# A change to a kernel

A Trainium2 kernel in Tile for eight cores. Each change is traced through the code before it is run; then its result is given, and at the end why.

## The inputs

From the reference program:

~~~python
kernel_name = 'mk_adaln_ffn_d2_seqx_r8_3965dc'
~~~

The reference program's inputs, by name, type and shape, before any split over the cores:

~~~text
x: bfloat16 [8, 128, 128]
cond_8: bfloat16 [8, 8]
L0_cond_W_base: bfloat16 [128, 128]
L0_cond_b_base: bfloat16 [128]
L0_cond_As: bfloat16 [8, 16, 128]
L0_cond_Bs: bfloat16 [8, 128, 16]
L0_ffn_router_w: bfloat16 [8, 128]
L0_ffn_w1: bfloat16 [8, 512, 128]
L0_ffn_b1: bfloat16 [8, 512]
L0_ffn_w2: bfloat16 [8, 128, 512]
L0_ffn_b2: bfloat16 [8, 128]
L1_cond_W_up: bfloat16 [8, 256, 128]
L1_cond_b_up: bfloat16 [8, 256]
L1_cond_W_gate: bfloat16 [8, 256, 128]
L1_cond_b_gate: bfloat16 [8, 256]
L1_cond_W_down: bfloat16 [8, 128, 256]
L1_cond_b_down: bfloat16 [8, 128]
L1_ffn_Wg: bfloat16 [128, 8]
L1_ffn_W1: bfloat16 [8, 128, 512]
L1_ffn_b1: bfloat16 [8, 512]
L1_ffn_W2: bfloat16 [8, 512, 128]
L1_ffn_b2: bfloat16 [8, 128]
~~~

## The kernel

This version passes the check below.

~~~python
import concourse.bass as bass
from concourse import mybir
from concourse.masks import make_identity
A = mybir.ActivationFunctionType
O = mybir.AluOpType
BF = mybir.dt.bfloat16
F32 = mybir.dt.float32
ALL8 = ("core_a", "core_b", "hbm")
GROUPS = [list(range(8))]
def input_shard_spec():
    return {"x": (ALL8, None, None), "cond_8": (ALL8, None)}
def kernel(tc, ins, outs):
    nc = tc.nc
    out = outs[0]
    ins = {k: v[tuple(slice(None) for _ in v.shape)] for k, v in ins.items()}
    with tc.sbuf_pool(name="sb", bufs=1) as P:
        def sb(name, shape, dt=BF):
            return P.tile(shape, dt, name=name)
        x_tc = sb("x_tc", [128, 128])
        wbase = sb("wbase", [128, 128])
        as_n = sb("as_n", [128, 128])
        bs_n = sb("bs_n", [128, 8, 16])
        w_er = sb("w_er", [128, 1])
        condr = sb("condr", [1, 8])
        bbase = sb("bbase", [1, 128])
        rw_n = sb("rw_n", [8, 128])
        b1r = sb("b1r", [8, 512])
        b2r = sb("b2r", [8, 128])
        w1n = [sb(f"w1n{e}", [128, 4, 128]) for e in range(8)]
        w2n = [sb(f"w2n{e}", [128, 512]) for e in range(8)]
        wu_n = sb("wu_n", [128, 2, 128])
        wg_n = sb("wg_n", [128, 2, 128])
        wd_n = sb("wd_n", [128, 256])
        bu_r = sb("bu_r", [1, 256])
        bg_r = sb("bg_r", [1, 256])
        bd_r = sb("bd_r", [1, 128])
        wgs = sb("wgs", [128, 8])
        B1r = sb("B1r", [8, 512])
        B2r = sb("B2r", [8, 128])
        W1 = [sb(f"W1_{q}", [128, 2, 512]) for q in range(4)]
        W2 = [sb(f"W2_{q}", [128, 2, 4, 128]) for q in range(4)]
        nc.sync.dma_start(out=condr[:], in_=ins["cond_8"])
        nc.scalar.dma_start(out=bs_n[:], in_=ins["L0_cond_Bs"].rearrange("e o r -> o e r"))
        nc.sync.dma_start(out=x_tc[:], in_=ins["x"][0])
        nc.scalar.dma_start(out=wbase[:], in_=ins["L0_cond_W_base"])
        nc.sync.dma_start(out=as_n[:], in_=ins["L0_cond_As"].rearrange("e r c -> (e r) c"))
        nc.gpsimd.dma_start(out=w_er[:], in_=ins["cond_8"][0].unsqueeze(1).to_broadcast([8, 16]))
        nc.gpsimd.dma_start(out=bbase[:], in_=ins["L0_cond_b_base"].unsqueeze(0))
        nc.gpsimd.dma_start(out=rw_n[:], in_=ins["L0_ffn_router_w"])
        nc.gpsimd.dma_start(out=b1r[:], in_=ins["L0_ffn_b1"])
        nc.gpsimd.dma_start(out=b2r[:], in_=ins["L0_ffn_b2"])
        for e in range(8):
            nc.sync.dma_start(out=w1n[e][:], in_=ins["L0_ffn_w1"][e].rearrange("(p j) c -> p j c", j=4))
            nc.sync.dma_start(out=w2n[e][:], in_=ins["L0_ffn_w2"][e])
        cmax = sb("cmax", [1, 8], F32)
        cidx = sb("cidx", [1, 8], mybir.dt.uint32)
        nc.vector.max(cmax[:], condr[:])
        nc.vector.max_index(cidx[:], cmax[:], condr[:])
        ei = nc.sync.value_load(cidx[0:1, 0:1], min_val=0, max_val=7)
        nc.sync.dma_start(out=wu_n[:], in_=ins["L1_cond_W_up"][bass.ds(ei, 1)].rearrange("a (p j) d -> p (a j) d", j=2))
        nc.sync.dma_start(out=wg_n[:], in_=ins["L1_cond_W_gate"][bass.ds(ei, 1)].rearrange("a (p j) d -> p (a j) d", j=2))
        nc.sync.dma_start(out=wd_n[:], in_=ins["L1_cond_W_down"][bass.ds(ei, 1)].rearrange("a d h -> d (a h)"))
        nc.sync.dma_start(out=bu_r[:], in_=ins["L1_cond_b_up"][bass.ds(ei, 1)])
        nc.sync.dma_start(out=bg_r[:], in_=ins["L1_cond_b_gate"][bass.ds(ei, 1)])
        nc.sync.dma_start(out=bd_r[:], in_=ins["L1_cond_b_down"][bass.ds(ei, 1)])
        nc.sync.dma_start(out=wgs[:], in_=ins["L1_ffn_Wg"])
        nc.sync.dma_start(out=B1r[:], in_=ins["L1_ffn_b1"])
        nc.sync.dma_start(out=B2r[:], in_=ins["L1_ffn_b2"])
        for q in range(4):
            nc.sync.dma_start(out=W1[q][:], in_=ins["L1_ffn_W1"][2 * q:2 * q + 2].rearrange("e h f -> h e f"))
            nc.sync.dma_start(out=W2[q][:], in_=ins["L1_ffn_W2"][2 * q:2 * q + 2].rearrange("e (p j) h -> p e j h", j=4))
        idf = sb("idf", [128, 128], F32)
        idb = sb("idb", [128, 128])
        sel = sb("sel", [40, 8, 128])
        ones = sb("ones", [1, 128])
        LT = sb("LT", [128, 128])
        wdg = sb("wdg", [128, 2, 40], F32)
        wgd = sb("wgd", [128, 40])
        make_identity(nc, idf[:])
        nc.vector.tensor_copy(idb[:], idf[:])
        nc.vector.memset(ones[:], 1.0)
        nc.vector.memset(sel[:], 0.0)
        nc.vector.tensor_copy(sel[0:8], idf[0:8, 0:8].unsqueeze(2).to_broadcast([8, 8, 128]))
        nc.vector.tensor_copy(sel[32:40], idf[32:40, 32:40].unsqueeze(2).to_broadcast([8, 8, 128]))
        nc.gpsimd.memset(LT[:], 0.0)
        nc.gpsimd.memset(wdg[:], 0.0)
        nc.gpsimd.memset(wgd[:], 0.0)
        bsT = sb("bsT", [128, 128])
        weh = sb("weh", [128, 128])
        wel = sb("wel", [128, 128])
        xT = sb("xT", [128, 128])
        xch = sb("xch", [128, 128])
        xcl = sb("xcl", [128, 128])
        rwT = sb("rwT", [128, 8])
        b1c = sb("b1c", [128, 4, 8], F32)
        wT = [sb(f"wT{e}", [128, 8, 128]) for e in range(8)]
        acc = sb("acc", [128, 128], F32)
        g = sb("g", [128, 8], F32)
        gb = sb("gb", [128, 8])
        gT = sb("gT", [8, 128])
        x1h = sb("x1h", [128, 128])
        x1l = sb("x1l", [128, 128])
        wuT = sb("wuT", [128, 6, 128])
        bdc = sb("bdc", [128, 1])
        with tc.psum_pool(name="p0", bufs=2) as Q, tc.sbuf_pool(name="s0", bufs=2) as S:
            pt = Q.tile([128, 1024], BF, name="pt", tag="tp")
            nc.tensor.transpose(pt[:, 0:128], bs_n[:].rearrange("o e r -> o (e r)"), idb[:])
            nc.tensor.transpose(pt[:, 128:256], x_tc[:], idb[:])
            nc.tensor.transpose(pt[:, 256:264], rw_n[:], idb[0:8, 0:8])
            for j in range(4):
                nc.tensor.transpose(pt[:, 264 + 8 * j:272 + 8 * j], b1r[:, j::4], idb[0:8, 0:8])
            nc.vector.tensor_scalar(bsT[:], pt[:, 0:128], w_er[:, 0:1], 2.0, O.mult, O.mult)
            nc.vector.tensor_copy(xT[:], pt[:, 128:256])
            nc.vector.tensor_copy(rwT[:], pt[:, 256:264])
            nc.vector.tensor_copy(b1c[:], pt[:, 264:296].rearrange("p (j e) -> p j e", j=4))
            pw = Q.tile([128, 128], F32, name="pw", tag="sm")
            nc.tensor.matmul(pw[:], lhsT=wbase[:], rhs=idb[:], start=True, stop=False)
            nc.tensor.matmul(pw[:], lhsT=as_n[:], rhs=bsT[:], start=False, stop=True)
            nc.scalar.activation(weh[:], pw[:], A.Copy)
            nc.vector.tensor_tensor(wel[:], pw[:], weh[:], O.subtract)
            px = Q.tile([128, 128], F32, name="px", tag="sm")
            nc.tensor.matmul(px[:], lhsT=bbase[:], rhs=ones[:], start=True, stop=False)
            nc.tensor.matmul(px[:], lhsT=weh[:], rhs=xT[:], start=False, stop=False)
            nc.tensor.matmul(px[:], lhsT=wel[:], rhs=xT[:], start=False, stop=True)
            nc.scalar.activation(xch[:], px[:], A.Copy)
            nc.vector.tensor_tensor(xcl[:], px[:], xch[:], O.subtract)
            pl = Q.tile([128, 8], F32, name="pl", tag="sm")
            nc.tensor.matmul(pl[:], lhsT=xch[:], rhs=rwT[:], start=True, stop=False)
            nc.tensor.matmul(pl[:], lhsT=xcl[:], rhs=rwT[:], start=False, stop=True)
            lg = sb("lg", [128, 8], F32)
            m8 = sb("m8", [128, 8], F32)
            th = sb("th", [128, 8], F32)
            ee = sb("ee", [128, 8], F32)
            zz = sb("zz", [128, 4], F32)
            nc.vector.tensor_copy(lg[:], pl[:])
            nc.vector.max(m8[:], lg[:])
            nc.vector.tensor_scalar(ee[:], lg[:], m8[:, 0:1], None, O.subtract)
            nc.scalar.activation(th[:], ee[:], A.Tanh, scale=0.5)
            nc.vector.tensor_scalar(ee[:], th[:], -1.0, 1.0, O.mult, O.add)
            nc.vector.reciprocal(ee[:], ee[:])
            nc.vector.scalar_tensor_tensor(ee[:], th[:], 1.0, ee[:], O.add, O.mult, accum_out=zz[:, 0:1])
            nc.vector.scalar_tensor_tensor(ee[:], lg[:], m8[:, 1:2], ee[:], O.is_ge, O.mult, accum_out=zz[:, 1:2])
            nc.vector.scalar_tensor_tensor(zz[:, 2:3], zz[:, 0:1], 1e-9, zz[:, 1:2], O.mult, O.add)
            nc.vector.reciprocal(zz[:, 3:4], zz[:, 2:3])
            nc.vector.tensor_scalar(g[:], ee[:], zz[:, 3:4], None, O.mult)
            nc.vector.tensor_copy(gb[:], g[:])
            pg = Q.tile([8, 128], BF, name="pg", tag="sm")
            nc.tensor.transpose(pg[:], gb[:], idb[:])
            nc.vector.tensor_copy(gT[:], pg[:])
            pa = Q.tile([128, 128], F32, name="pa", tag="sm")
            nc.tensor.matmul(pa[:], lhsT=idb[:], rhs=x_tc[:], start=True, stop=False)
            nc.tensor.matmul(pa[:], lhsT=gT[:], rhs=b2r[:], start=False, stop=True)
            nc.scalar.activation(acc[:], pa[:], A.Copy)
            def transp(e):
                t = Q.tile([128, 8, 128], BF, name="t", tag="tp")
                for j in range(4):
                    nc.tensor.transpose(t[:, j], w1n[e][:, j], idb[:])
                for j in range(4):
                    nc.tensor.transpose(t[:, 4 + j], w2n[e][:, j::4], idb[:])
                nc.vector.tensor_copy(wT[e][:], t[:])
            hts = {}
            def up(e):
                u = Q.tile([128, 4, 128], F32, name="u", tag="up")
                h = S.tile([128, 4, 128], BF, name="h", tag="h")
                for j in range(4):
                    nc.tensor.matmul(u[:, j], lhsT=wT[e][:, j], rhs=xch[:], start=True, stop=True)
                for j in range(4):
                    nc.scalar.activation(h[:, j], u[:, j], A.Relu, bias=b1c[:, j, e:e + 1])
                hts[e] = h
            def down(e):
                y = Q.tile([128, 128], F32, name="y", tag="y")
                h = hts[e]
                for j in range(4):
                    nc.tensor.matmul(y[:], lhsT=h[:, j], rhs=wT[e][:, 4 + j], start=(j == 0), stop=(j == 3))
                nc.vector.scalar_tensor_tensor(acc[:], y[:], g[:, e:e + 1], acc[:], O.mult, O.add)
            transp(0)
            transp(1)
            up(0)
            for e in range(8):
                if e + 2 < 8:
                    transp(e + 2)
                if e + 1 < 8:
                    up(e + 1)
                down(e)
                if e == 5:
                    t = Q.tile([128, 8, 128], BF, name="t", tag="tp")
                    for j in range(2):
                        nc.tensor.transpose(t[:, j], wu_n[:, j], idb[:])
                        nc.tensor.transpose(t[:, 2 + j], wg_n[:, j], idb[:])
                        nc.tensor.transpose(t[:, 4 + j], wd_n[:, j::2], idb[:])
                    nc.vector.tensor_copy(wuT[:], t[:, 0:6])
                    pd = Q.tile([128, 3, 8], F32, name="pd", tag="sm")
                    for j in range(2):
                        nc.tensor.matmul(pd[:, j], lhsT=wd_n[:, j::2], rhs=wgs[:], start=True, stop=True)
                    nc.tensor.matmul(pd[:, 2, 0:1], lhsT=bd_r[:], rhs=ones[:, 0:1], start=True, stop=True)
                    nc.vector.tensor_copy(wdg[:, :, 0:8], pd[:, 0:2])
                    nc.vector.tensor_copy(wdg[:, :, 32:40], pd[:, 0:2])
                    nc.vector.tensor_copy(bdc[:], pd[:, 2, 0:1])
                    nc.vector.tensor_copy(wgd[:, 0:8], wgs[:])
                    nc.vector.tensor_copy(wgd[:, 32:40], wgs[:])
            px1 = Q.tile([128, 128], F32, name="px1", tag="sm")
            nc.tensor.transpose(px1[:], acc[:], idf[:])
            nc.scalar.activation(x1h[:], px1[:], A.Copy)
            nc.vector.tensor_tensor(x1l[:], px1[:], x1h[:], O.subtract)
        sil = sb("sil", [128, 2, 128], F32)
        hid = sb("hid", [128, 2, 128], F32)
        hidb = sb("hidb", [128, 2, 128])
        xc1 = sb("xc1", [128, 128])
        LA = sb("LA", [64, 8, 128])
        sc = sb("sc", [128, 8], F32)
        nsc = sb("nsc", [128, 8], F32)
        G = sb("G", [128, 8], F32)
        cnt = sb("cnt", [128, 8], F32)
        gm = sb("gm", [128, 8], F32)
        ob = sb("ob", [128, 128])
        every = sb("every", [128, 8, 128])
        with tc.psum_pool(name="p1", bufs=2) as Q, tc.sbuf_pool(name="s1", bufs=2) as S:
            pu = Q.tile([128, 2, 512], F32, name="pu", tag="rk")
            pgt = Q.tile([128, 2, 512], F32, name="pgt", tag="rk")
            for j in range(2):
                nc.tensor.matmul(pu[:, j, 0:128], lhsT=bu_r[:, j::2], rhs=ones[:], start=True, stop=False)
                nc.tensor.matmul(pgt[:, j, 0:128], lhsT=bg_r[:, j::2], rhs=ones[:], start=True, stop=False)
            for src, last in ((x1h, False), (x1l, True)):
                for j in range(2):
                    nc.tensor.matmul(pu[:, j, 0:128], lhsT=wuT[:, j], rhs=src[:], start=False, stop=last)
                for j in range(2):
                    nc.tensor.matmul(pgt[:, j, 0:128], lhsT=wuT[:, 2 + j], rhs=src[:], start=False, stop=last)
            nc.scalar.activation(sil[:], pu[:, :, 0:128], A.Silu)
            nc.vector.tensor_tensor(hid[:], sil[:], pgt[:, :, 0:128], O.mult)
            nc.scalar.activation(hidb[:], hid[:], A.Copy)
            ps = Q.tile([40, 128], F32, name="ps", tag="up")
            nc.tensor.matmul(ps[:], lhsT=wgd[:], rhs=bdc[:, 0:1].to_broadcast([128, 128]), start=True, stop=False)
            for j in range(2):
                nc.tensor.matmul(ps[:], lhsT=wdg[:, j], rhs=hid[:, j], start=False, stop=(j == 1))
            pc = Q.tile([128, 128], F32, name="pc", tag="up")
            nc.tensor.matmul(pc[:], lhsT=bd_r[:], rhs=ones[:], start=True, stop=False)
            for j in range(2):
                nc.tensor.matmul(pc[:], lhsT=wuT[:, 4 + j], rhs=hidb[:, j], start=False, stop=(j == 1))
            nc.vector.tensor_copy(LT[0:40], ps[:])
            nc.vector.tensor_tensor(LT[32:40], ps[32:40], LT[32:40], O.subtract)
            with tc.collective(replica_groups=GROUPS, shared_outs=[LA[:]], sems=1) as cc:
                (recv,) = cc.sems
                cc.remote_dma_broadcast_einops(LA[:], LT[0:64], remote_sem=recv, repeat="R p f -> S p R f")
                cc.wait_inc(recv, 16, acquire=[LA[:]])
            nc.scalar.activation(xc1[:], pc[:], A.Copy)
            po = Q.tile([128, 8], F32, name="po", tag="up")
            nc.tensor.matmul(po[:], lhsT=LT[0:40], rhs=sel[:, :, 0], start=True, stop=True)
            nc.vector.tensor_copy(sc[:], po[:])
            nc.vector.tensor_scalar(nsc[:], po[:], -1.0, None, O.mult)
            nc.scalar.activation(G[:], sc[:], A.Tanh, scale=0.5)
            nc.vector.tensor_scalar(G[:], G[:], 0.5, 0.5, O.mult, O.add)
            ys = [Q.tile([128, 4, 128], F32, name=f"ys{i}", tag="y") for i in range(2)]
            hs = {}
            def up1(e):
                u = Q.tile([128, 4, 128], F32, name="u1", tag="up")
                h = S.tile([128, 4, 128], BF, name="h1", tag="h")
                w = W1[e // 2][:, e % 2]
                for j in range(4):
                    nc.tensor.matmul(u[:, j], lhsT=B1r[:, j::4], rhs=sel[0:8, e], start=True, stop=False)
                    nc.tensor.matmul(u[:, j], lhsT=w[:, j::4], rhs=xc1[:], start=False, stop=True)
                nc.scalar.activation(h[:], u[:], A.Gelu)
                hs[e] = h
            def down1(e):
                y = ys[e // 4][:, e % 4]
                w = W2[e // 2][:, e % 2]
                nc.tensor.matmul(y, lhsT=sel[0:8, e], rhs=B2r[:], start=True, stop=False)
                for j in range(4):
                    nc.tensor.matmul(y, lhsT=hs[e][:, j], rhs=w[:, j], start=False, stop=(j == 3))
            for e in range(8):
                up1(e)
                if e:
                    down1(e - 1)
            down1(7)
            for n, e in enumerate(range(8)):
                r = Q.tile([128, 2, 512], F32, name="r", tag="rk")
                for k in range(2):
                    nc.tensor.matmul(r[:, k], lhsT=sel[:, e], rhs=LA[0:40, 4 * k:4 * k + 4].rearrange("p r t -> p (r t)"), start=True, stop=True)
                junk = S.tile([128, 2, 512], BF, name="junk", tag="junk")
                if e % 2 == 0:
                    nc.vector.tensor_scalar(junk[:], r[:], sc[:, e:e + 1], 0.0, O.is_gt, O.add, accum_out=cnt[:, e:e + 1])
                    nc.vector.scalar_tensor_tensor(gm[:, e:e + 1], cnt[:, e:e + 1], 255.5, G[:, e:e + 1], O.is_lt, O.mult)
                else:
                    nc.scalar.activation(junk[:], r[:], A.Sign, bias=nsc[:, e:e + 1], accum_out=cnt[:, e:e + 1])
                    nc.vector.scalar_tensor_tensor(gm[:, e:e + 1], cnt[:, e:e + 1], -512.0, G[:, e:e + 1], O.is_lt, O.mult)
                dst = ob if n == 7 else acc
                nc.vector.scalar_tensor_tensor(dst[:], ys[e // 4][:, e % 4], gm[:, e:e + 1], acc[:], O.mult, O.add)
            with tc.collective(replica_groups=GROUPS, shared_outs=[every[:]], sems=1) as cc:
                (recv,) = cc.sems
                cc.remote_dma_broadcast_einops(every[:], ob[:], remote_sem=recv, repeat="R p f -> S p R f")
                cc.wait_inc(recv, 16, acquire=[every[:]])
            nc.sync.dma_start(out=out.rearrange("r p f -> p r f"), in_=every[:])
~~~

## The check

Each version is built for the chip and then run in the instruction-level simulator with its race detector on. The run must end, and the outputs must be finite and agree with the reference within bounds. A version can fail by a data race, a semaphore race, a deadlock, NaN or inf, wrong values, a read of memory that it has not written, or a refusal by the build. The simulator fills memory that was never written with NaN and refuses most reads of bytes that still belong to an earlier tile. Tile gives a tile its slot at its first write; tiles of one tag take their slots in the order in which the code first writes them, while other ready work may be reordered; a deadlock over slots is found when the kernel is built.

## Change 1, to the kernel above

~~~diff
--- before.py
+++ after.py
@@ -3,6 +3,7 @@
 from concourse.masks import make_identity
 A = mybir.ActivationFunctionType
 O = mybir.AluOpType
+E = mybir.EngineType
 BF = mybir.dt.bfloat16
 F32 = mybir.dt.float32
 ALL8 = ("core_a", "core_b", "hbm")
@@ -13,78 +14,40 @@
     nc = tc.nc
     out = outs[0]
     ins = {k: v[tuple(slice(None) for _ in v.shape)] for k, v in ins.items()}
-    with tc.sbuf_pool(name="sb", bufs=1) as P:
+    with tc.sbuf_pool(name="sb", bufs=1) as P, tc.psum_pool(name="ps", bufs=1) as Q:
         def sb(name, shape, dt=BF):
             return P.tile(shape, dt, name=name)
+        def ps(name, shape, bank, dt=F32):
+            return Q.tile(shape, dt, name=name, offset=2048 * bank)
         x_tc = sb("x_tc", [128, 128])
         wbase = sb("wbase", [128, 128])
         as_n = sb("as_n", [128, 128])
         bs_n = sb("bs_n", [128, 8, 16])
         w_er = sb("w_er", [128, 1])
         condr = sb("condr", [1, 8])
-        bbase = sb("bbase", [1, 128])
-        rw_n = sb("rw_n", [8, 128])
-        b1r = sb("b1r", [8, 512])
-        b2r = sb("b2r", [8, 128])
+        padA = sb("padA", [128, 896])
+        rw_n, b1r, b2r, bbase = padA[:, 0:128], padA[:, 128:640], padA[:, 640:768], padA[:, 768:896]
+        padB = sb("padB", [128, 1280])
+        B1r, B2r, bd_r = padB[:, 0:512], padB[:, 512:640], padB[:, 640:768]
+        bu_r, bg_r = padB[:, 768:1024], padB[:, 1024:1280]
         w1n = [sb(f"w1n{e}", [128, 4, 128]) for e in range(8)]
         w2n = [sb(f"w2n{e}", [128, 512]) for e in range(8)]
         wu_n = sb("wu_n", [128, 2, 128])
         wg_n = sb("wg_n", [128, 2, 128])
         wd_n = sb("wd_n", [128, 256])
-        bu_r = sb("bu_r", [1, 256])
-        bg_r = sb("bg_r", [1, 256])
-        bd_r = sb("bd_r", [1, 128])
         wgs = sb("wgs", [128, 8])
-        B1r = sb("B1r", [8, 512])
-        B2r = sb("B2r", [8, 128])
         W1 = [sb(f"W1_{q}", [128, 2, 512]) for q in range(4)]
         W2 = [sb(f"W2_{q}", [128, 2, 4, 128]) for q in range(4)]
-        nc.sync.dma_start(out=condr[:], in_=ins["cond_8"])
-        nc.scalar.dma_start(out=bs_n[:], in_=ins["L0_cond_Bs"].rearrange("e o r -> o e r"))
-        nc.sync.dma_start(out=x_tc[:], in_=ins["x"][0])
-        nc.scalar.dma_start(out=wbase[:], in_=ins["L0_cond_W_base"])
-        nc.sync.dma_start(out=as_n[:], in_=ins["L0_cond_As"].rearrange("e r c -> (e r) c"))
-        nc.gpsimd.dma_start(out=w_er[:], in_=ins["cond_8"][0].unsqueeze(1).to_broadcast([8, 16]))
-        nc.gpsimd.dma_start(out=bbase[:], in_=ins["L0_cond_b_base"].unsqueeze(0))
-        nc.gpsimd.dma_start(out=rw_n[:], in_=ins["L0_ffn_router_w"])
-        nc.gpsimd.dma_start(out=b1r[:], in_=ins["L0_ffn_b1"])
-        nc.gpsimd.dma_start(out=b2r[:], in_=ins["L0_ffn_b2"])
-        for e in range(8):
-            nc.sync.dma_start(out=w1n[e][:], in_=ins["L0_ffn_w1"][e].rearrange("(p j) c -> p j c", j=4))
-            nc.sync.dma_start(out=w2n[e][:], in_=ins["L0_ffn_w2"][e])
-        cmax = sb("cmax", [1, 8], F32)
-        cidx = sb("cidx", [1, 8], mybir.dt.uint32)
-        nc.vector.max(cmax[:], condr[:])
-        nc.vector.max_index(cidx[:], cmax[:], condr[:])
-        ei = nc.sync.value_load(cidx[0:1, 0:1], min_val=0, max_val=7)
-        nc.sync.dma_start(out=wu_n[:], in_=ins["L1_cond_W_up"][bass.ds(ei, 1)].rearrange("a (p j) d -> p (a j) d", j=2))
-        nc.sync.dma_start(out=wg_n[:], in_=ins["L1_cond_W_gate"][bass.ds(ei, 1)].rearrange("a (p j) d -> p (a j) d", j=2))
-        nc.sync.dma_start(out=wd_n[:], in_=ins["L1_cond_W_down"][bass.ds(ei, 1)].rearrange("a d h -> d (a h)"))
-        nc.sync.dma_start(out=bu_r[:], in_=ins["L1_cond_b_up"][bass.ds(ei, 1)])
-        nc.sync.dma_start(out=bg_r[:], in_=ins["L1_cond_b_gate"][bass.ds(ei, 1)])
-        nc.sync.dma_start(out=bd_r[:], in_=ins["L1_cond_b_down"][bass.ds(ei, 1)])
-        nc.sync.dma_start(out=wgs[:], in_=ins["L1_ffn_Wg"])
-        nc.sync.dma_start(out=B1r[:], in_=ins["L1_ffn_b1"])
-        nc.sync.dma_start(out=B2r[:], in_=ins["L1_ffn_b2"])
-        for q in range(4):
-            nc.sync.dma_start(out=W1[q][:], in_=ins["L1_ffn_W1"][2 * q:2 * q + 2].rearrange("e h f -> h e f"))
-            nc.sync.dma_start(out=W2[q][:], in_=ins["L1_ffn_W2"][2 * q:2 * q + 2].rearrange("e (p j) h -> p e j h", j=4))
         idf = sb("idf", [128, 128], F32)
         idb = sb("idb", [128, 128])
-        sel = sb("sel", [40, 8, 128])
-        ones = sb("ones", [1, 128])
+        sel = sb("sel", [128, 8, 128])
+        ones = sb("ones", [128, 128])
         LT = sb("LT", [128, 128])
-        wdg = sb("wdg", [128, 2, 40], F32)
-        wgd = sb("wgd", [128, 40])
-        make_identity(nc, idf[:])
-        nc.vector.tensor_copy(idb[:], idf[:])
-        nc.vector.memset(ones[:], 1.0)
-        nc.vector.memset(sel[:], 0.0)
-        nc.vector.tensor_copy(sel[0:8], idf[0:8, 0:8].unsqueeze(2).to_broadcast([8, 8, 128]))
-        nc.vector.tensor_copy(sel[32:40], idf[32:40, 32:40].unsqueeze(2).to_broadcast([8, 8, 128]))
-        nc.gpsimd.memset(LT[:], 0.0)
-        nc.gpsimd.memset(wdg[:], 0.0)
-        nc.gpsimd.memset(wgd[:], 0.0)
+        LA = sb("LA", [128, 8, 128])
+        wdg = sb("wdg", [128, 2, 128], F32)
+        wgd = sb("wgd", [128, 128])
+        gbp = sb("gbp", [128, 128])
+        warm = sb("warm", [128, 128])
         bsT = sb("bsT", [128, 128])
         weh = sb("weh", [128, 128])
         wel = sb("wel", [128, 128])
@@ -96,194 +59,301 @@
         wT = [sb(f"wT{e}", [128, 8, 128]) for e in range(8)]
         acc = sb("acc", [128, 128], F32)
         g = sb("g", [128, 8], F32)
-        gb = sb("gb", [128, 8])
-        gT = sb("gT", [8, 128])
+        gT = sb("gT", [128, 128])
         x1h = sb("x1h", [128, 128])
         x1l = sb("x1l", [128, 128])
         wuT = sb("wuT", [128, 6, 128])
         bdc = sb("bdc", [128, 1])
-        with tc.psum_pool(name="p0", bufs=2) as Q, tc.sbuf_pool(name="s0", bufs=2) as S:
-            pt = Q.tile([128, 1024], BF, name="pt", tag="tp")
+        hb = [sb(f"h{i}", [128, 4, 128]) for i in range(3)]
+        cmax = sb("cmax", [1, 8], F32)
+        cidx = sb("cidx", [1, 8], mybir.dt.uint32)
+        lg = sb("lg", [128, 8], F32)
+        m8 = sb("m8", [128, 8], F32)
+        th = sb("th", [128, 8], F32)
+        ee = sb("ee", [128, 8], F32)
+        zz = sb("zz", [128, 4], F32)
+        sil = sb("sil", [128, 2, 128], F32)
+        hid = sb("hid", [128, 2, 128], F32)
+        hidb = sb("hidb", [128, 2, 128])
+        xc1 = sb("xc1", [128, 128])
+        sc = sb("sc", [128, 8], F32)
+        nsc = sb("nsc", [128, 8], F32)
+        G = sb("G", [128, 8], F32)
+        cnt = sb("cnt", [128, 8, 2], F32)
+        cn2 = sb("cn2", [128, 8], F32)
+        gm = sb("gm", [128, 8], F32)
+        ob = sb("ob", [128, 128])
+        every = sb("every", [128, 8, 128])
+        jv = [sb(f"jv{i}", [128, 512]) for i in range(2)]
+        ja = [sb(f"ja{i}", [128, 512]) for i in range(2)]
+        dummy_bank = [None]
+        def dummies(n, bank):
+            if n:
+                d = ps("dum", [128, 128], bank)
+                for _ in range(n):
+                    nc.tensor.matmul(d[:], lhsT=warm[:], rhs=warm[:], start=True, stop=True)
+        with tc.manual_schedule():
+            nc.vector.memset(warm[:], 0.0)
+            nc.vector.memset(padA[:].bitcast(F32), 0.0)
+            make_identity(nc, idf[:])
+            nc.gpsimd.memset(padB[:].bitcast(F32), 0.0)
+            nc.vector.memset(ones[:].bitcast(F32), 0.0)
+            nc.vector.memset(ones[0:1], 1.0)
+            nc.scalar.preload_act_table_set("silu_and_others")
+            nc.sync.dma_start(out=x_tc[:], in_=ins["x"][0])
+            nc.scalar.dma_start(out=bs_n[:], in_=ins["L0_cond_Bs"].rearrange("e o r -> o e r"))
+            nc.sync.dma_start(out=wbase[:], in_=ins["L0_cond_W_base"])
+            nc.scalar.dma_start(out=w_er[:], in_=ins["cond_8"][0].unsqueeze(1).to_broadcast([8, 16]))
+            nc.sync.dma_start(out=as_n[:], in_=ins["L0_cond_As"].rearrange("e r c -> (e r) c"))
+            nc.scalar.dma_start(out=condr[:], in_=ins["cond_8"])
+            nc.gpsimd.dma_start(out=rw_n[0:8], in_=ins["L0_ffn_router_w"])
+            nc.gpsimd.dma_start(out=b1r[0:8], in_=ins["L0_ffn_b1"])
+            nc.gpsimd.dma_start(out=bbase[0:1], in_=ins["L0_cond_b_base"].unsqueeze(0))
+            nc.gpsimd.dma_start(out=b2r[0:8], in_=ins["L0_ffn_b2"])
+            for e in range(8):
+                nc.sync.dma_start(out=w1n[e][:], in_=ins["L0_ffn_w1"][e].rearrange("(p j) c -> p j c", j=4))
+                nc.sync.dma_start(out=w2n[e][:], in_=ins["L0_ffn_w2"][e])
+            nc.vector.tensor_copy(idb[:], idf[:])
+            nc.vector.max(cmax[:], condr[:])
+            nc.vector.max_index(cidx[:], cmax[:], condr[:])
+            ei = nc.sync.value_load(cidx[0:1, 0:1], min_val=0, max_val=7)
+            nc.sync.dma_start(out=wu_n[:], in_=ins["L1_cond_W_up"][bass.ds(ei, 1)].rearrange("a (p j) d -> p (a j) d", j=2))
+            nc.sync.dma_start(out=wg_n[:], in_=ins["L1_cond_W_gate"][bass.ds(ei, 1)].rearrange("a (p j) d -> p (a j) d", j=2))
+            nc.sync.dma_start(out=wd_n[:], in_=ins["L1_cond_W_down"][bass.ds(ei, 1)].rearrange("a d h -> d (a h)"))
+            nc.sync.dma_start(out=wgs[:], in_=ins["L1_ffn_Wg"])
+            nc.sync.dma_start(out=bu_r[0:1], in_=ins["L1_cond_b_up"][bass.ds(ei, 1)])
+            nc.sync.dma_start(out=bg_r[0:1], in_=ins["L1_cond_b_gate"][bass.ds(ei, 1)])
+            nc.sync.dma_start(out=bd_r[0:1], in_=ins["L1_cond_b_down"][bass.ds(ei, 1)])
+            nc.sync.dma_start(out=B1r[0:8], in_=ins["L1_ffn_b1"])
+            nc.sync.dma_start(out=B2r[0:8], in_=ins["L1_ffn_b2"])
+            for q in range(4):
+                nc.sync.dma_start(out=W1[q][:], in_=ins["L1_ffn_W1"][2 * q:2 * q + 2].rearrange("e h f -> h e f"))
+                nc.sync.dma_start(out=W2[q][:], in_=ins["L1_ffn_W2"][2 * q:2 * q + 2].rearrange("e (p j) h -> p e j h", j=4))
+            nc.gpsimd.memset(gbp[:].bitcast(F32), 0.0)
+            nc.gpsimd.memset(LT[:].bitcast(F32), 0.0)
+            nc.gpsimd.memset(LA[64:128].bitcast(F32), 0.0)
+            nc.gpsimd.memset(wdg[:], 0.0)
+            nc.gpsimd.memset(wgd[:].bitcast(F32), 0.0)
+            nc.gpsimd.memset(sel[:].bitcast(F32), 0.0)
+            nc.gpsimd.tensor_copy(sel[0:8], idf[0:8, 0:8].unsqueeze(2).to_broadcast([8, 8, 128]))
+            nc.gpsimd.tensor_copy(sel[32:40], idf[32:40, 32:40].unsqueeze(2).to_broadcast([8, 8, 128]))
+            nc.gpsimd.tensor_copy(wgd[:, 0:8], wgs[:])
+            nc.gpsimd.tensor_copy(wgd[:, 32:40], wgs[:])
+            dummies(24, 5)
+            pt = ps("pt", [128, 1024], 0, BF)
+            nc.tensor.transpose(pt[:, 128:256], x_tc[:], idb[:])
             nc.tensor.transpose(pt[:, 0:128], bs_n[:].rearrange("o e r -> o (e r)"), idb[:])
-            nc.tensor.transpose(pt[:, 128:256], x_tc[:], idb[:])
-            nc.tensor.transpose(pt[:, 256:264], rw_n[:], idb[0:8, 0:8])
-            for j in range(4):
-                nc.tensor.transpose(pt[:, 264 + 8 * j:272 + 8 * j], b1r[:, j::4], idb[0:8, 0:8])
             nc.vector.tensor_scalar(bsT[:], pt[:, 0:128], w_er[:, 0:1], 2.0, O.mult, O.mult)
             nc.vector.tensor_copy(xT[:], pt[:, 128:256])
-            nc.vector.tensor_copy(rwT[:], pt[:, 256:264])
-            nc.vector.tensor_copy(b1c[:], pt[:, 264:296].rearrange("p (j e) -> p j e", j=4))
-            pw = Q.tile([128, 128], F32, name="pw", tag="sm")
+            pw = ps("pw", [128, 128], 6)
             nc.tensor.matmul(pw[:], lhsT=wbase[:], rhs=idb[:], start=True, stop=False)
+            dummies(2, 5)
             nc.tensor.matmul(pw[:], lhsT=as_n[:], rhs=bsT[:], start=False, stop=True)
+            pr = ps("pr", [128, 40], 4, BF)
+            nc.tensor.transpose(pr[:, 0:8], rw_n, idb[:, 0:8])
+            for j in range(4):
+                nc.tensor.transpose(pr[:, 8 + 8 * j:16 + 8 * j], b1r[:, j::4], idb[:, 0:8])
             nc.scalar.activation(weh[:], pw[:], A.Copy)
             nc.vector.tensor_tensor(wel[:], pw[:], weh[:], O.subtract)
-            px = Q.tile([128, 128], F32, name="px", tag="sm")
-            nc.tensor.matmul(px[:], lhsT=bbase[:], rhs=ones[:], start=True, stop=False)
+            nc.vector.tensor_copy(rwT[:], pr[:, 0:8])
+            nc.vector.tensor_copy(b1c[:], pr[:, 8:40].rearrange("p (j e) -> p j e", j=4))
+            def transp(e):
+                t = ps(f"t{e}", [128, 8, 128], e % 2, BF)
+                for j in range(4):
+                    nc.tensor.transpose(t[:, j], w1n[e][:, j], idb[:])
+                for j in range(4):
+                    nc.tensor.transpose(t[:, 4 + j], w2n[e][:, j::4], idb[:])
+                nc.vector.tensor_copy(wT[e][:], t[:])
+            def up(e):
+                u = ps(f"u{e}", [128, 4, 128], 2 + e % 2)
+                h = hb[e % 3]
+                for j in range(4):
+                    nc.tensor.matmul(u[:, j], lhsT=wT[e][:, j], rhs=xch[:], start=True, stop=True)
+                for j in range(4):
+                    if e == 7 and j % 2 == 1:
+                        nc.vector.tensor_scalar(h[:, j], u[:, j], b1c[:, j, e:e + 1], 0.0, O.add, O.max)
+                    else:
+                        nc.scalar.activation(h[:, j], u[:, j], A.Relu, bias=b1c[:, j, e:e + 1])
+            def down(e):
+                y = ps(f"y{e}", [128, 128], 4 + e % 2)
+                h = hb[e % 3]
+                for j in range(4):
+                    nc.tensor.matmul(y[:], lhsT=h[:, j], rhs=wT[e][:, 4 + j], start=(j == 0), stop=(j == 3))
+                return y
+            def comb(e, y):
+                nc.vector.scalar_tensor_tensor(acc[:], y[:], g[:, e:e + 1], acc[:], O.mult, O.add)
+            px = ps("px", [128, 128], 7)
+            nc.tensor.matmul(px[:], lhsT=bbase, rhs=ones[:], start=True, stop=False)
             nc.tensor.matmul(px[:], lhsT=weh[:], rhs=xT[:], start=False, stop=False)
             nc.tensor.matmul(px[:], lhsT=wel[:], rhs=xT[:], start=False, stop=True)
             nc.scalar.activation(xch[:], px[:], A.Copy)
             nc.vector.tensor_tensor(xcl[:], px[:], xch[:], O.subtract)
-            pl = Q.tile([128, 8], F32, name="pl", tag="sm")
+            transp(0)
+            pl = ps("pl", [128, 8], 6)
             nc.tensor.matmul(pl[:], lhsT=xch[:], rhs=rwT[:], start=True, stop=False)
             nc.tensor.matmul(pl[:], lhsT=xcl[:], rhs=rwT[:], start=False, stop=True)
-            lg = sb("lg", [128, 8], F32)
-            m8 = sb("m8", [128, 8], F32)
-            th = sb("th", [128, 8], F32)
-            ee = sb("ee", [128, 8], F32)
-            zz = sb("zz", [128, 4], F32)
             nc.vector.tensor_copy(lg[:], pl[:])
             nc.vector.max(m8[:], lg[:])
             nc.vector.tensor_scalar(ee[:], lg[:], m8[:, 0:1], None, O.subtract)
             nc.scalar.activation(th[:], ee[:], A.Tanh, scale=0.5)
+            transp(1)
+            up(0)
             nc.vector.tensor_scalar(ee[:], th[:], -1.0, 1.0, O.mult, O.add)
             nc.vector.reciprocal(ee[:], ee[:])
             nc.vector.scalar_tensor_tensor(ee[:], th[:], 1.0, ee[:], O.add, O.mult, accum_out=zz[:, 0:1])
             nc.vector.scalar_tensor_tensor(ee[:], lg[:], m8[:, 1:2], ee[:], O.is_ge, O.mult, accum_out=zz[:, 1:2])
+            transp(2)
             nc.vector.scalar_tensor_tensor(zz[:, 2:3], zz[:, 0:1], 1e-9, zz[:, 1:2], O.mult, O.add)
             nc.vector.reciprocal(zz[:, 3:4], zz[:, 2:3])
             nc.vector.tensor_scalar(g[:], ee[:], zz[:, 3:4], None, O.mult)
-            nc.vector.tensor_copy(gb[:], g[:])
-            pg = Q.tile([8, 128], BF, name="pg", tag="sm")
-            nc.tensor.transpose(pg[:], gb[:], idb[:])
+            nc.vector.tensor_scalar(gbp[:, 0:8], ee[:], zz[:, 3:4], None, O.mult)
+            up(1)
+            ys = {0: down(0)}
+            transp(3)
+            pg = ps("pg", [128, 128], 6, BF)
+            nc.tensor.transpose(pg[:], gbp[:], idb[:])
             nc.vector.tensor_copy(gT[:], pg[:])
-            pa = Q.tile([128, 128], F32, name="pa", tag="sm")
+            pa = ps("pa", [128, 128], 7)
             nc.tensor.matmul(pa[:], lhsT=idb[:], rhs=x_tc[:], start=True, stop=False)
-            nc.tensor.matmul(pa[:], lhsT=gT[:], rhs=b2r[:], start=False, stop=True)
-            nc.scalar.activation(acc[:], pa[:], A.Copy)
-            def transp(e):
-                t = Q.tile([128, 8, 128], BF, name="t", tag="tp")
-                for j in range(4):
-                    nc.tensor.transpose(t[:, j], w1n[e][:, j], idb[:])
-                for j in range(4):
-                    nc.tensor.transpose(t[:, 4 + j], w2n[e][:, j::4], idb[:])
-                nc.vector.tensor_copy(wT[e][:], t[:])
-            hts = {}
-            def up(e):
-                u = Q.tile([128, 4, 128], F32, name="u", tag="up")
-                h = S.tile([128, 4, 128], BF, name="h", tag="h")
-                for j in range(4):
-                    nc.tensor.matmul(u[:, j], lhsT=wT[e][:, j], rhs=xch[:], start=True, stop=True)
-                for j in range(4):
-                    nc.scalar.activation(h[:, j], u[:, j], A.Relu, bias=b1c[:, j, e:e + 1])
-                hts[e] = h
-            def down(e):
-                y = Q.tile([128, 128], F32, name="y", tag="y")
-                h = hts[e]
-                for j in range(4):
-                    nc.tensor.matmul(y[:], lhsT=h[:, j], rhs=wT[e][:, 4 + j], start=(j == 0), stop=(j == 3))
-                nc.vector.scalar_tensor_tensor(acc[:], y[:], g[:, e:e + 1], acc[:], O.mult, O.add)
-            transp(0)
-            transp(1)
-            up(0)
-            for e in range(8):
-                if e + 2 < 8:
-                    transp(e + 2)
-                if e + 1 < 8:
-                    up(e + 1)
-                down(e)
+            up(2)
+            nc.tensor.matmul(pa[:], lhsT=gT[:], rhs=b2r, start=False, stop=True)
+            nc.vector.tensor_copy(acc[:], pa[:])
+            for e in range(1, 8):
+                if e + 3 < 8:
+                    transp(e + 3)
+                comb(e - 1, ys[e - 1])
                 if e == 5:
-                    t = Q.tile([128, 8, 128], BF, name="t", tag="tp")
+                    t = ps("tc1", [128, 6, 128], 0, BF)
                     for j in range(2):
                         nc.tensor.transpose(t[:, j], wu_n[:, j], idb[:])
                         nc.tensor.transpose(t[:, 2 + j], wg_n[:, j], idb[:])
                         nc.tensor.transpose(t[:, 4 + j], wd_n[:, j::2], idb[:])
-                    nc.vector.tensor_copy(wuT[:], t[:, 0:6])
-                    pd = Q.tile([128, 3, 8], F32, name="pd", tag="sm")
+                    nc.vector.tensor_copy(wuT[:], t[:])
+                    pd = ps("pd", [128, 3, 8], 6)
                     for j in range(2):
                         nc.tensor.matmul(pd[:, j], lhsT=wd_n[:, j::2], rhs=wgs[:], start=True, stop=True)
-                    nc.tensor.matmul(pd[:, 2, 0:1], lhsT=bd_r[:], rhs=ones[:, 0:1], start=True, stop=True)
+                    nc.tensor.matmul(pd[:, 2, 0:1], lhsT=bd_r, rhs=ones[:, 0:1], start=True, stop=True)
                     nc.vector.tensor_copy(wdg[:, :, 0:8], pd[:, 0:2])
                     nc.vector.tensor_copy(wdg[:, :, 32:40], pd[:, 0:2])
                     nc.vector.tensor_copy(bdc[:], pd[:, 2, 0:1])
-                    nc.vector.tensor_copy(wgd[:, 0:8], wgs[:])
-                    nc.vector.tensor_copy(wgd[:, 32:40], wgs[:])
-            px1 = Q.tile([128, 128], F32, name="px1", tag="sm")
+                if e + 2 < 8:
+                    up(e + 2)
+                ys[e] = down(e)
+            pu = ps("pu", [128, 2, 512], 0)
+            pgt = ps("pgt", [128, 2, 512], 2)
+            for j in range(2):
+                nc.tensor.matmul(pu[:, j, 0:128], lhsT=bu_r[:, j::2], rhs=ones[:], start=True, stop=False)
+                nc.tensor.matmul(pgt[:, j, 0:128], lhsT=bg_r[:, j::2], rhs=ones[:], start=True, stop=False)
+            comb(7, ys[7])
+            px1 = ps("px1", [128, 128], 6)
+            dummies(4, 7)
             nc.tensor.transpose(px1[:], acc[:], idf[:])
             nc.scalar.activation(x1h[:], px1[:], A.Copy)
             nc.vector.tensor_tensor(x1l[:], px1[:], x1h[:], O.subtract)
-        sil = sb("sil", [128, 2, 128], F32)
-        hid = sb("hid", [128, 2, 128], F32)
-        hidb = sb("hidb", [128, 2, 128])
-        xc1 = sb("xc1", [128, 128])
-        LA = sb("LA", [64, 8, 128])
-        sc = sb("sc", [128, 8], F32)
-        nsc = sb("nsc", [128, 8], F32)
-        G = sb("G", [128, 8], F32)
-        cnt = sb("cnt", [128, 8], F32)
-        gm = sb("gm", [128, 8], F32)
-        ob = sb("ob", [128, 128])
-        every = sb("every", [128, 8, 128])
-        with tc.psum_pool(name="p1", bufs=2) as Q, tc.sbuf_pool(name="s1", bufs=2) as S:
-            pu = Q.tile([128, 2, 512], F32, name="pu", tag="rk")
-            pgt = Q.tile([128, 2, 512], F32, name="pgt", tag="rk")
-            for j in range(2):
-                nc.tensor.matmul(pu[:, j, 0:128], lhsT=bu_r[:, j::2], rhs=ones[:], start=True, stop=False)
-                nc.tensor.matmul(pgt[:, j, 0:128], lhsT=bg_r[:, j::2], rhs=ones[:], start=True, stop=False)
+            dummies(5, 7)
             for src, last in ((x1h, False), (x1l, True)):
                 for j in range(2):
                     nc.tensor.matmul(pu[:, j, 0:128], lhsT=wuT[:, j], rhs=src[:], start=False, stop=last)
                 for j in range(2):
                     nc.tensor.matmul(pgt[:, j, 0:128], lhsT=wuT[:, 2 + j], rhs=src[:], start=False, stop=last)
             nc.scalar.activation(sil[:], pu[:, :, 0:128], A.Silu)
+            nc.scalar.preload_act_table_set("gelu_and_others")
             nc.vector.tensor_tensor(hid[:], sil[:], pgt[:, :, 0:128], O.mult)
-            nc.scalar.activation(hidb[:], hid[:], A.Copy)
-            ps = Q.tile([40, 128], F32, name="ps", tag="up")
-            nc.tensor.matmul(ps[:], lhsT=wgd[:], rhs=bdc[:, 0:1].to_broadcast([128, 128]), start=True, stop=False)
+            nc.vector.tensor_copy(hidb[:], hid[:])
+            pS = ps("pS", [128, 128], 4)
+            nc.tensor.matmul(pS[:], lhsT=wgd[:], rhs=bdc[:, 0:1].to_broadcast([128, 128]), start=True, stop=False)
+            pc = ps("pc", [128, 128], 5)
+            nc.tensor.matmul(pc[:], lhsT=bd_r, rhs=ones[:], start=True, stop=False)
+            dummies(9, 7)
             for j in range(2):
-                nc.tensor.matmul(ps[:], lhsT=wdg[:, j], rhs=hid[:, j], start=False, stop=(j == 1))
-            pc = Q.tile([128, 128], F32, name="pc", tag="up")
-            nc.tensor.matmul(pc[:], lhsT=bd_r[:], rhs=ones[:], start=True, stop=False)
+                nc.tensor.matmul(pS[:], lhsT=wdg[:, j], rhs=hid[:, j], start=False, stop=(j == 1))
             for j in range(2):
                 nc.tensor.matmul(pc[:], lhsT=wuT[:, 4 + j], rhs=hidb[:, j], start=False, stop=(j == 1))
-            nc.vector.tensor_copy(LT[0:40], ps[:])
-            nc.vector.tensor_tensor(LT[32:40], ps[32:40], LT[32:40], O.subtract)
-            with tc.collective(replica_groups=GROUPS, shared_outs=[LA[:]], sems=1) as cc:
+            nc.vector.tensor_copy(LT[0:40], pS[0:40])
+            nc.vector.tensor_tensor(LT[32:40], pS[32:40], LT[32:40], O.subtract)
+            with tc.collective(replica_groups=GROUPS, shared_outs=[LA[0:64]], sems=1) as cc:
                 (recv,) = cc.sems
-                cc.remote_dma_broadcast_einops(LA[:], LT[0:64], remote_sem=recv, repeat="R p f -> S p R f")
-                cc.wait_inc(recv, 16, acquire=[LA[:]])
+                cc.remote_dma_broadcast_einops(LA[0:64], LT[0:64], remote_sem=recv, repeat="R p f -> S p R f")
+                cc.wait_inc(recv, 16, acquire=[LA[0:64]])
             nc.scalar.activation(xc1[:], pc[:], A.Copy)
-            po = Q.tile([128, 8], F32, name="po", tag="up")
-            nc.tensor.matmul(po[:], lhsT=LT[0:40], rhs=sel[:, :, 0], start=True, stop=True)
+            po = ps("po", [128, 8], 7)
+            dummies(4, 6)
+            nc.tensor.matmul(po[:], lhsT=LT[:], rhs=sel[:, :, 0], start=True, stop=True)
             nc.vector.tensor_copy(sc[:], po[:])
             nc.vector.tensor_scalar(nsc[:], po[:], -1.0, None, O.mult)
             nc.scalar.activation(G[:], sc[:], A.Tanh, scale=0.5)
             nc.vector.tensor_scalar(G[:], G[:], 0.5, 0.5, O.mult, O.add)
-            ys = [Q.tile([128, 4, 128], F32, name=f"ys{i}", tag="y") for i in range(2)]
-            hs = {}
+            yb = [ps(f"yb{i}", [128, 4, 128], 6 + i) for i in range(2)]
             def up1(e):
-                u = Q.tile([128, 4, 128], F32, name="u1", tag="up")
-                h = S.tile([128, 4, 128], BF, name="h1", tag="h")
+                u = ps(f"v{e}", [128, 4, 128], 4 + e % 2)
                 w = W1[e // 2][:, e % 2]
                 for j in range(4):
-                    nc.tensor.matmul(u[:, j], lhsT=B1r[:, j::4], rhs=sel[0:8, e], start=True, stop=False)
+                    nc.tensor.matmul(u[:, j], lhsT=B1r[:, j::4], rhs=sel[:, e], start=True, stop=False)
                     nc.tensor.matmul(u[:, j], lhsT=w[:, j::4], rhs=xc1[:], start=False, stop=True)
-                nc.scalar.activation(h[:], u[:], A.Gelu)
-                hs[e] = h
+                nc.scalar.activation(hb[e % 3][:], u[:], A.Gelu)
             def down1(e):
-                y = ys[e // 4][:, e % 4]
+                y = yb[e // 4][:, e % 4]
                 w = W2[e // 2][:, e % 2]
-                nc.tensor.matmul(y, lhsT=sel[0:8, e], rhs=B2r[:], start=True, stop=False)
-                for j in range(4):
-                    nc.tensor.matmul(y, lhsT=hs[e][:, j], rhs=w[:, j], start=False, stop=(j == 3))
-            for e in range(8):
+                nc.tensor.matmul(y, lhsT=sel[:, e], rhs=B2r, start=True, stop=False)
+                for j in range(4):
+                    nc.tensor.matmul(y, lhsT=hb[e % 3][:, j], rhs=w[:, j], start=False, stop=(j == 3))
+            def fill(e, k):
+                bank = (0 if e % 2 == 0 else 2) + k
+                r = ps(f"r{e}_{k}", [128, 512], bank)
+                nc.tensor.matmul(r[:], lhsT=sel[:, e], rhs=LA[:, 4 * k:4 * k + 4].rearrange("p r t -> p (r t)"), start=True, stop=True)
+                if e % 2 == 0:
+                    nc.vector.tensor_scalar(jv[k][:], r[:], sc[:, e:e + 1], 0.0, O.is_gt, O.add, accum_out=cnt[:, e, k:k + 1])
+                else:
+                    nc.scalar.activation(ja[k][:], r[:], A.Sign, bias=nsc[:, e:e + 1], accum_out=cnt[:, e, k:k + 1])
+            def mask(e):
+                thr = 255.5 if e % 2 == 0 else -512.0
+                nc.vector.tensor_tensor(cn2[:, e:e + 1], cnt[:, e, 0:1], cnt[:, e, 1:2], O.add)
+                nc.vector.scalar_tensor_tensor(gm[:, e:e + 1], cn2[:, e:e + 1], thr, G[:, e:e + 1], O.is_lt, O.mult)
+            def comb1(e, last=False):
+                nc.vector.scalar_tensor_tensor((ob if last else acc)[:], yb[e // 4][:, e % 4], gm[:, e:e + 1], acc[:], O.mult, O.add)
+            up1(0)
+            for e in range(1, 5):
                 up1(e)
-                if e:
-                    down1(e - 1)
+                down1(e - 1)
+            fill(0, 0)
+            fill(0, 1)
+            up1(5)
+            down1(4)
+            fill(2, 0)
+            fill(1, 0)
+            fill(2, 1)
+            fill(1, 1)
+            up1(6)
+            down1(5)
+            mask(0)
+            comb1(0)
+            fill(4, 0)
+            fill(3, 0)
+            fill(4, 1)
+            fill(3, 1)
+            mask(2)
+            comb1(2)
+            up1(7)
+            down1(6)
+            mask(1)
+            comb1(1)
             down1(7)
-            for n, e in enumerate(range(8)):
-                r = Q.tile([128, 2, 512], F32, name="r", tag="rk")
-                for k in range(2):
-                    nc.tensor.matmul(r[:, k], lhsT=sel[:, e], rhs=LA[0:40, 4 * k:4 * k + 4].rearrange("p r t -> p (r t)"), start=True, stop=True)
-                junk = S.tile([128, 2, 512], BF, name="junk", tag="junk")
-                if e % 2 == 0:
-                    nc.vector.tensor_scalar(junk[:], r[:], sc[:, e:e + 1], 0.0, O.is_gt, O.add, accum_out=cnt[:, e:e + 1])
-                    nc.vector.scalar_tensor_tensor(gm[:, e:e + 1], cnt[:, e:e + 1], 255.5, G[:, e:e + 1], O.is_lt, O.mult)
-                else:
-                    nc.scalar.activation(junk[:], r[:], A.Sign, bias=nsc[:, e:e + 1], accum_out=cnt[:, e:e + 1])
-                    nc.vector.scalar_tensor_tensor(gm[:, e:e + 1], cnt[:, e:e + 1], -512.0, G[:, e:e + 1], O.is_lt, O.mult)
-                dst = ob if n == 7 else acc
-                nc.vector.scalar_tensor_tensor(dst[:], ys[e // 4][:, e % 4], gm[:, e:e + 1], acc[:], O.mult, O.add)
+            fill(6, 0)
+            fill(5, 0)
+            fill(6, 1)
+            fill(5, 1)
+            mask(4)
+            comb1(4)
+            mask(3)
+            comb1(3)
+            fill(7, 0)
+            fill(7, 1)
+            mask(6)
+            comb1(6)
+            mask(5)
+            comb1(5)
+            mask(7)
+            comb1(7, last=True)
             with tc.collective(replica_groups=GROUPS, shared_outs=[every[:]], sems=1) as cc:
                 (recv,) = cc.sems
                 cc.remote_dma_broadcast_einops(every[:], ob[:], remote_sem=recv, repeat="R p f -> S p R f")
~~~

### Trace

1. The diff, hunk by hunk.
 - Head: adds `E = mybir.EngineType`, which no line uses.
 - Pools: one PSUM pool `ps` with `bufs=1`; each tile is placed with `offset=2048 * bank`. `p0`, `p1`, `s0`, `s1` and their tags go.
 - Row operands: `rw_n`, `b1r`, `b2r`, `bbase` become slices of `padA`; `B1r`, `B2r`, `bd_r`, `bu_r`, `bg_r` slices of `padB`. `sel`, `ones`, `LA`, `wdg`, `wgd`, `gbp`, `gT` grow to 128 rows or columns.
 - All work is under `tc.manual_schedule()`; `dummies` add matmuls of `warm` into banks 5, 6, 7.
 - Layer 0: h buffers `hb[0..2]`, banks 0/1 for t, 2/3 for u, 4/5 for y, 6/7 for small tiles. Expert 7's Relu is split between ACT and DVE. The router transposes move to `pr`, bank 4.
 - Layer 1: `pS` and `pc` in banks 4/5, `po` in 7, `yb` in 6/7, `r` in 0..3. The count is in two halves, `cnt[:, e, k]`, summed by `mask`. Table preloads are added. The first collective writes `LA[0:64]`.

2. Who writes the padded bytes? `padA` is zeroed by `nc.vector.memset(padA[:].bitcast(F32), 0.0)` (896 bf16 = 448 fp32 per partition), then the DMAs fill `rw_n[0:8]`, `b1r[0:8]`, `b2r[0:8]`, `bbase[0:1]`. The columns 0:128, 128:640, 640:768, 768:896 tile it exactly. `padB` has 512+128+128+256+256 = 1280 columns, zeroed on gpsimd before the DMAs in code order. Write-after-write on one tile is tracked. `ones` is zeroed and row 0 set to 1. Nothing unwritten is read.

3. Do the wider contractions change a sum? `px` adds `bbase` (rows 1.. zero) times `ones` (rows 1.. zero): row 0 alone counts. `gT` is the transpose of `gbp`, whose columns 8.. were zeroed, and `b2r` rows 8.. are zero. `B1r[:, j::4]` meets `sel[:, e]`, which has ones in row e and row 32+e; `padB` row 32+e is zero, so no bias is doubled. The same holds for `B2r`. Closed.

4. Scores. `wgd` columns 8:32 and 40:128 are zero, as in `wdg`, so `pS` rows outside 0:8 and 32:40 are zero. `LT[0:40]` takes `pS[0:40]`, `LT[32:40]` the residual, and the rest is a memset zero. `po` uses all 128 rows of `LT` and `sel[:, :, 0]`: hi plus lo, as before. `fill` reads all of `LA`: rows 0:64 from the collective, 64:128 from `nc.gpsimd.memset(LA[64:128].bitcast(F32), 0.0)`. A peer's write goes to rows 0:64 only, so it is disjoint from the memset. No NaN times zero arises.

5. Is `nc.tensor.transpose(pr[:, 0:8], rw_n, idb[:, 0:8])` legal with a non-square identity? By the Trainium skill's TensorE page, a transpose is a matmul, `out = in.T @ identity`: K = 128, M = 128, N = 8. Row k<8 of the identity slice selects column k, giving `rw_n[k, :]`; the rest add zeros. Shapes fit `[128, 8]`. Each bf16 output starts on a 4-byte boundary (16-byte blocks) and has an even count, so the paired writes land properly. Whether the builder insists on a square identity is not visible; that stays a small risk.

6. Can the fixed order deadlock? Each engine runs its instructions in the order of the code. Every wait found points to an earlier line, so the code order itself is a valid execution, provided no tile's slot waits for a later line. The bank sequences are as follows.
 - Bank 0: pt, t0, t2, t4, t6, tc1, pu, r0_0, r2_0, r4_0, r6_0. Bank 1: t1, t3, t5, t7, pu's half, r*_1.
 - Bank 2: u0, u2, u4, u6, pgt, r1_0 and on. Bank 3: u1 .. u7, pgt's half, r1_1 and on.
 - Bank 4: pr, y0, y2, y4, y6, pS, v0 and on. Bank 5: dum, dum, y1, y3, y5, y7, pc, v1 and on.
 - Bank 6: pw, pl, pg, pd, px1, dum, yb0. Bank 7: px, pa, dum, dum, dum, po, yb1.
 Is any earlier tile read after its successor's first write? y0 is read by `comb(0, ys[0])` at e=1; y2 is written by `down(2)` at e=2. y1 is read at e=2 before `down(3)`. y7 is read by `comb(7, ys[7])` before pc. `pr` is copied to `rwT` and `b1c` before `down(0)`. `po` is read by sc and nsc before `down1(4)` writes yb1. No tile is.

7. Two open tiles at one bank? pw is open over `dummies(2, 5)`, bank 5 against 6. pa is open over `up(2)` (bank 2); pg's bank 6 is separate. pu/pgt are open over `dummies(4, 7)`, px1 (6) and `dummies(5, 7)`. pS and pc are open over `dummies(9, 7)`. No start flag clears another group's bits. In `yb0`, `down1(1)` clears the bank's bits after `down1(0)` has finished; data stays.

8. Loop counts. transp: 0, 1, 2, 3 before the loop, then 4..7 at e=1..4. up: 0, 1, 2, then 3..7 at e=1..5. down: 0, then 1..7. comb: 0..6 in the loop, then 7. hb: `up(3)` writes hb[0] after `down(0)` read it; `up(7)` at e=5 writes hb[1], last read by `down(4)` at e=4; `up1(0)` writes hb[0] after `down(6)`. Tracked write-after-read covers these.

9. Expert 7's split: ACT reads `u[:, 0]` and `u[:, 2]` while DVE reads `u[:, 1]` and `u[:, 3]`, all in bank 3. The Trainium skill's PSUM page says even two reads by different engines collide in a bank and quadrant. Is anything ordering them? Tile serializes any same-bank pair of two engines within a tensor; a manual order leaves the semaphores generated. Add then max with 0 equals Relu with bias. Closed on that property.

10. Layer 1 tail. Even fills are on DVE in banks 0/1, odd fills on ACT in banks 2/3, so the two engines never share. `comb1(0)` reads yb0 after `down1(3)`; PE is then in bank 7. `comb1(4)` comes after `down1(7)`, the last writer of bank 7. Fills cover 0, 2, 1, 4, 3, 6, 5, 7; each mask follows both of its fills. A half sums 512 entries, and `cn2` restores 1024: the thresholds 255.5 and -512 stay right. `comb1(7, last=True)` adds into `ob` with all the others in acc.

11. DMA and register. `value_load` on sync waits for `max_index` on DVE, which waits for `condr` from the scalar queue and, earlier on DVE, `idf` from gpsimd. gpsimd's `wgd` copies wait for `wgs` on sync; nothing that `value_load` and the input loads on sync wait for is behind them, since the `padB` memset is earlier. `w_er` moves to the scalar queue with no cast, as `condr` from the same input is copied on a hardware queue too.

12. Tables. After `preload_act_table_set("gelu_and_others")` come Copy, Tanh, Gelu and Sign. The Trainium skill's ScalarE page says a function missing from the set gives wrong results, but also that a back-end pass puts in a load where one is needed. The preload is thus a matter of speed.

13. Weighing. No unwritten byte, cycle or wrong sum was found. The riskiest new access is the two-engine read of u7's bank, closed by same-bank serialization. Residual risk lies in builder rules that cannot be seen: the narrow identity, `dum` reused at several offsets, a collective on a slice. The forecast is a pass.

Verdict before the run: it passes the check (chance of passing: 77 in 100).

### Result

The version passed the check.

## Why change 1 passed

A near version read memory that it had not written, or went out of bounds:

~~~text
concourse.bass_interp.WorkerFailure: Worker process crashed during simulation: 1 (exit code 1), 2 (exit code 1), 3 (exit code 1), 4 (exit code 1), 5 (exit code 1), 6 (exit code 1), 7 (exit code 1)
Worker 1 raised RuntimeError: Attempt to read data for sbuf tensor cidx_172 (id: 78) accessed memory that's uninitialized
(The other workers' errors are in this exception's `raised`, and on stderr.)
~~~

From that version to this one (the hunks that bear on the fault; 8 others are left out):

~~~diff
--- before.py
+++ after.py
@@ -113,4 +114,7 @@
                 nc.sync.dma_start(out=w1n[e][:], in_=ins["L0_ffn_w1"][e].rearrange("(p j) c -> p j c", j=4))
                 nc.sync.dma_start(out=w2n[e][:], in_=ins["L0_ffn_w2"][e])
+            nc.vector.tensor_copy(idb[:], idf[:])
+            nc.vector.max(cmax[:], condr[:])
+            nc.vector.max_index(cidx[:], cmax[:], condr[:])
             ei = nc.sync.value_load(cidx[0:1, 0:1], min_val=0, max_val=7)
             nc.sync.dma_start(out=wu_n[:], in_=ins["L1_cond_W_up"][bass.ds(ei, 1)].rearrange("a (p j) d -> p (a j) d", j=2))
@@ -138,7 +141,4 @@
             nc.gpsimd.tensor_copy(wgd[:, 32:40], wgs[:])
             dummies(24, 5)
-            nc.vector.tensor_copy(idb[:], idf[:])
-            nc.vector.max(cmax[:], condr[:])
-            nc.vector.max_index(cidx[:], cmax[:], condr[:])
             pt = ps("pt", [128, 1024], 0, BF)
             nc.tensor.transpose(pt[:, 128:256], x_tc[:], idb[:])
~~~

Rebuilding the whole kernel under `tc.manual_schedule()` could have put a read ahead of its writer in the code, and in the near version it did. The rule, from the code and the message together: dependencies are recorded as instructions are traced, so a read is ordered only behind writes that stand earlier in the code.

The register load `ei = nc.sync.value_load(cidx[0:1, 0:1], min_val=0, max_val=7)` selects the layer-1 expert. In the passing version `nc.vector.max(cmax[:], condr[:])` and `nc.vector.max_index(cidx[:], cmax[:], condr[:])` stand directly before it, after the `condr` DMA, so the load waits for DVE.

The near version kept both lines after `dummies(24, 5)`, behind the `value_load`. At the load `cidx` had no earlier writer, so nothing made sync wait. The message names that tile: "sbuf tensor cidx_172 ... accessed memory that's uninitialized". The later `max_index` could only be ordered after the read, not before it. The kernel before the change had the same safe order: max, max_index, load.

The trace in hindsight. The forecast was right. Step 11 decided it: "`value_load` on sync waits for `max_index` on DVE", which holds because `max_index` is the earlier line. Step 13 nevertheless ranked the two-engine read of u7's bank as the riskiest access; the near version broke at `cidx`. "`idf` from gpsimd" in step 11 is a guess, since the body of `make_identity` is not printed. The result settles for build and simulator the doubts about the narrow identity `idb[:, 0:8]`, the repeated `dum` tiles and the collective on `LA[0:64]`. No chip run is shown.

To carry over. When a kernel is regrouped by hand under a manual schedule, check that the writer of every register load's source still stands before the load in the code, because a later writer gives the load nothing to wait for.
